# A change to a kernel

A Trainium2 kernel in raw Bass. Each change is traced through the code before it is run; then its result is given, and at the end why.

## The inputs

From the reference program:

~~~python
kernel_name = 'mk_macaron_d1_jaxref_r8_4761d8'
_drawn_inputs = setup_inputs
def setup_inputs(seed: int=0):
    np.random.seed(seed)
    _w = jnp.asarray
    def _L0_attn_setup():
        import jax, jax.numpy as jnp
        import numpy as np
        B, S, D = (2, 256, 256)
        H = 16
        HD = D // H
        key = jax.random.key(seed)
        ks = jax.random.split(key, 6)
        s = 1.0 / np.sqrt(D)
        return {'inputs': jax.random.normal(ks[0], (B, S, D), dtype=jnp.float32), 'w_q': jax.random.normal(ks[1], (D, D), dtype=jnp.float32) * s, 'w_k': jax.random.normal(ks[2], (D, D), dtype=jnp.float32) * s, 'w_v': jax.random.normal(ks[3], (D, D), dtype=jnp.float32) * s, 'w_o': jax.random.normal(ks[4], (D, D), dtype=jnp.float32) * s, 'b_o': jax.random.normal(ks[5], (D,), dtype=jnp.float32) * 0.02}
    _L0_attn_in = _L0_attn_setup()
    def _L0_ffn_setup():
        import jax, jax.numpy as jnp
        import numpy as np
        NUM_EXPERTS = 8
        TOP_K = 2
        key = jax.random.key(seed)
        ks = jax.random.split(key, 5)
        B, L, D, H = (2, 256, 256, 512)
        return {'layer_input': jax.random.normal(ks[0], (B, L, D), jnp.float32), 'router_weight': jax.random.normal(ks[1], (NUM_EXPERTS, D), jnp.float32) * 0.02, 'w_in': jax.random.normal(ks[2], (NUM_EXPERTS, 2 * H, D), jnp.float32) * 0.02, 'w_out': jax.random.normal(ks[3], (NUM_EXPERTS, D, H), jnp.float32) * 0.02, 'bias': jax.random.normal(ks[4], (D,), jnp.float32) * 0.02}
    _L0_ffn_in = _L0_ffn_setup()
    _d = {'L0_attn_inputs': _L0_attn_in['inputs'], 'L0_attn_w_q': _L0_attn_in['w_q'], 'L0_attn_w_k': _L0_attn_in['w_k'], 'L0_attn_w_v': _L0_attn_in['w_v'], 'L0_attn_w_o': _L0_attn_in['w_o'], 'L0_attn_b_o': _L0_attn_in['b_o'], 'L0_ffn_router_weight': _L0_ffn_in['router_weight'], 'L0_ffn_w_in': _L0_ffn_in['w_in'], 'L0_ffn_w_out': _L0_ffn_in['w_out'], 'L0_ffn_bias': _L0_ffn_in['bias']}
    _x0 = _d['L0_attn_inputs']
    _d['L0_attn_inputs'] = jax.random.normal(jax.random.fold_in(jax.random.key(seed), 1), (4, 256, 256), dtype=_x0.dtype)
    del _x0
    return _d
def setup_inputs(seed=0):
    import zlib
    import numpy as np
    out = dict(_drawn_inputs(seed))
    spreads = {}
    factors = {'L0_attn_b_o': 2.732,
     'L0_ffn_router_weight': 3.912,
     'L0_ffn_w_in': 3.387,
     'L0_ffn_w_out': 3.394}
    for name, (base, spread) in spreads.items():
        noise = np.random.default_rng([zlib.crc32(name.encode()), seed]).standard_normal(out[name].shape)
        drawn = base * np.exp(spread * noise) if base else spread * noise
        out[name] = jnp.asarray(drawn.astype(out[name].dtype))
    for name, factor in factors.items():
        out[name] = (out[name] * factor).astype(out[name].dtype)
    return out
~~~

## The kernel

This version passes the check below. Parts that the changes do not touch are left out, as marked.

~~~python
from contextlib import ExitStack
import numpy as np
import concourse.bass as bass
from concourse import mybir
ALU = mybir.AluOpType
ACT = mybir.ActivationFunctionType
F32 = mybir.dt.float32
F16 = mybir.dt.float16
BF16 = mybir.dt.bfloat16
I32 = mybir.dt.int32
U32 = mybir.dt.uint32
F32R = mybir.dt.float32r
AX_X = mybir.AxisListType.X
P = 128
BATCH, SEQ, D = 4, 256, 256
T = BATCH * SEQ
TILES = T // P
DK = D // P
E, TOPK, H = 8, 2, 512
HK = H // P
HEADS, HD = 16, 16
HPC = P // HD
HPAIRS = HEADS // 2
CPAIRS = HPC // 2
SLAG = 2
# ... lines 26 to 32 left out
DVE_ROWS = tuple(tuple((i, k) for i in range(T // P // 2) for k in range(TOPK) if (i, k) not in rows) for rows in PE_ROWS)
PAIRS = TOPK * TILES
NEG = -1.0e30
AHEAD = 4
FULL = TOPK * T // P
PEELED = 7
LOOPED = (BLOCKS - 2 - PEELED) // 2
AFTER = PEELED + 2 * LOOPED
EARLY = 3
CONSTS = 24
# ... lines 43 to 49 stand in the diff
GROUPS = (range(0, TILES // 2), range(TILES // 2, TILES - 2), range(TILES - 2, TILES))
LBANK = (3, 7, 2)
OBANK = (7, 4)
CHUNK_STEP = (0, 3)
SUM_STEP, OUT_STEP = 5, 6
# ... lines 55 to 61 stand in the diff
WARM_FINISH = (3, 2, 1)
TPAIRS = TILES // 2
EPS = 1e-5
def build(nc, x_in, wq_in, wk_in, wv_in, wo_in, bo_in, wr_in, win_in, wout_in, bias_in, out):
    with ExitStack() as ctx:
        def sb(name, shape, dt=F32):
            return ctx.enter_context(nc.sbuf_tensor(name, shape, dt))
        def sem(name):
            return ctx.enter_context(nc.semaphore(name))
        bank = [ctx.enter_context(nc.psum_tensor(f"bank{i}", [P, 512], F32)) for i in range(8)]
# ... lines 72 to 80 left out
        with ExitStack() as room:
            def room_sb(name, shape, dt=F32):
                return room.enter_context(nc.sbuf_tensor(name, shape, dt))
            v = room_sb("v", [P, TILES, HEADS, 3 * HD], BF16)
            v_rest = [room_sb(f"v_rest{u}", [P, HEADS, HD]) for u in range(VSLOTS)]
            with ExitStack() as inner_room:
                k_head = [inner_room.enter_context(nc.sbuf_tensor(f"k_head{u}", [P, 2, 2, SEQ], F32R)) for u in range(KSLOTS)]
            xnT_late = room_sb("xnT_late", [P, DK, T])
            wq, wk, wv, wo = [room_sb(name, [P, DK, D]) for name in ("wq", "wk", "wv", "wo")]
        w_out = sb("w_out", [P, E, HK, D])
        ctxT = wv
        xT_hi = [sb(f"xT_hi{u}", [P, DK, P], F32R) for u in range(2)]
# ... lines 93 to 103 stand in the diff
            room_sb("block_place", [P, 2 * 2 * D + 2 * H])
            gT_hi = room_sb("gT_hi", [P, HK, P], F32R)
            gT_lo = room_sb("gT_lo", [P, HK, P], F32R)
            wo_hi = [room_sb(f"wo_hi{u}", [P, HK, D], F32R) for u in range(2)]
            wo_lo = room_sb("wo_lo", [P, HK, D], F32R)
            gated_last = [room_sb(f"gated_last{part}", [P, D], F32R) for part in range(2)]
        with ExitStack() as room:
            gated_before = [room_sb("gated_before0", [P, D], F32R), room_sb("y_place", [P, D]),
                            room_sb("gated_before1", [P, D], F32R)]
# ... lines 113 to 127 left out
        row_hot, at_hot = view(arena, at, [PAIRS, P], F16)
        blk_hot, at_hot = view(arena, at_hot, [PAIRS, BLOCKS + 1], F16)
        blk_pair, at_hot = view(arena, at_hot, [PAIRS, BLOCKS + 1], F16)
# ... lines 131 to 143 left out
        ident = sb("ident", [P, P])
        ident_b = sb("ident_b", [P, P], BF16)
        neg_mask = sb("neg_mask", [P, P], BF16)
        before = sb("before", [P, P], F16)
        ones = sb("ones", [P, P], F16)
# ... lines 149 to 152 left out
        row_nos = sb("row_nos", [P, P], F16)
        blk_nos = sb("blk_nos", [P, BLOCKS + 1], F16)
        pair_id = sb("pair_id", [P, PAIRS, 2], F16)
# ... lines 156 to 166 left out
        chosen = sb("chosen", [P, TILES, E], F16)
# ... lines 168 to 185 left out
        row_twice = sb("row_twice", [P, PAIRS, 2], F16)
        block_twice = sb("block_twice", [P, PAIRS, 2], F16)
# ... lines 188 to 195 left out
        neg_max = [sb(f"neg_max{u}", [P, 2, 2]) for u in range(2)]
        row_sum = placed[:, :, :, :].rearrange("p k i e -> p (k i e)")\
            .rearrange("p (b q h) -> p b q h", b=BATCH, q=2)
# ... lines 199 to 261 left out
        v_rest_ready = sem("v_rest_ready")
        v_second_ready = sem("v_second_ready")
        v_ready = sem("v_ready")
        qk_done = sem("qk_done")
        qk_hi_ready = sem("qk_hi_ready")
        k_hi_ready = sem("k_hi_ready")
        k_lo_ready = sem("k_lo_ready")
        qk_ready = sem("qk_ready")
        k_head_ready = sem("k_head_ready")
        tail_scored = sem("tail_scored")
        head_scored = sem("head_scored")
        tail_max_done = sem("tail_max_done")
# ... lines 274 to 282 stand in the diff
        ctx_ready = sem("ctx_ready")
        ctxT_done = sem("ctxT_done")
        ctxT_ready = sem("ctxT_ready")
        o_done = sem("o_done")
        attn_added = sem("attn_added")
        stats_done = sem("stats_done")
        block = ctx.enter_context(nc.Block())
        def logits_bank(t):
            return bank[LBANK[[t in tiles for tiles in GROUPS].index(True)]]
        def after_first(f, j, n):
            return f or not isinstance(j, int) or j >= n
        def y_bank(j):
            return 1 if isinstance(j, int) and j == BLOCKS - 1 else 6
        def reach(eng, signal, count):
            if not isinstance(count, int) or count > 0:
                eng.wait_ge(signal, count)
        def sweep(eng, step):
            step(0, False, True)
            with eng.Fori(1, BATCH) as b:
                step(b, True, True)
            step(BATCH, True, False)
        def steps_of(new):
            return range(HPAIRS if new else SUM_STEP)
        def divide(eng, b):
            eng.wait_ge(inv_ready, b)
            eng.wait_ge(ctx_summed, b * 2)
            for qt in range(2):
                ins = eng.tensor_tensor(ctxv[:, qt, :, :], ctxv[:, qt, :, :],
                                        bc(inv_sum[:, qt, :], 2, [P, HEADS, HD]), ALU.mult)
# ... lines 312 to 320 left out
        def _(sp):
            for i in range(TPAIRS):
                rows = slice(2 * i, 2 * i + 2)
                sp.dma_start(x[:, rows, :], x_rows[:, rows, :]).then_inc(x_loaded[i], 16)
            sp.dma_start(wr[:, :, :], wr_in.rearrange("(k p) e -> p k e", p=P)).then_inc(router_loaded, 16)
            def load_w_out(e):
                sp.dma_start(w_out[:, e, :, :], wout_in[e].rearrange("(k p) n -> p k n", p=P)).then_inc(wout_loaded[e], 16)
            def pass_on_w_out():
                for e in range(E):
                    sp.wait_ge(wout_loaded[e], 32)
                    sp.sem_inc(wout_ready)
            def load_w_in(e):
                sp.dma_start(w_raw[:, e, :, :], win_in[e].rearrange("(k p) n -> p k n", p=P)).then_inc(win_loaded[e], 16)
# ... lines 334 to 336 left out
            load_w_out(1)
            load_w_in(EARLY)
            for parity in range(2):
                sp.wait_ge(gathered[parity], 16)
            load_w_out(2)
            for e in range(EARLY + 1, E):
                load_w_in(e)
                load_w_out(e - 1)
                sp.wait_ge(win_loaded[e - 1], 16)
# ... lines 346 to 353 stand in the diff
                            sp.wait_ge(gathered[0], 16 * (EVEN + 1))
                            sp.wait_ge(gathered[1], 16 * (ODD + 1))
                        load_w_out(e)
                    pass_on_w_out()
                sp.wait_ge(slots_ready, f + 1)
                sp.dma_start(gate_rows, gate[:, :, :]).then_inc(gates_stored, 16)
                sp.wait_ge(rows_zeroed, 16 * LAST * (f + 1))
                sp.wait_ge(scattered[0], 16 * S_EVEN * (f + 1))
                sp.wait_ge(scattered[1], 16 * S_ODD * (f + 1))
                for i in range(TPAIRS):
                    two = slice(2 * i, 2 * i + 2)
                    sp.dma_start(y_in[:, :, two, :], y_rows[:, :, two, :]).then_inc(y_loaded[i], 16)
                if f == 0:
                    sp.wait_ge(wo_lo_ready, BLOCKS)
                    for dst, src in ((wq, wq_in), (wk, wk_in), (wv, wv_in), (wo, wo_in)):
                        sp.dma_start(dst[:, :, :], src.rearrange("(k p) n -> p k n", p=P)).then_inc(attn_w_loaded, 16)
            for i in range(0, TILES, 2):
                sp.wait_ge(x_added, TILES + i + 2)
                sp.dma_start(out_rows[:, i:i + 2, :], x[:, i:i + 2, :]).then_inc(out_stored, 16)
            sp.wait_ge(out_stored, 16 * TPAIRS)
        @block.gpsimd
        def _(pool):
# ... lines 376 to 380 left out
            def iota(t, pattern, base, mult):
                then(pool.iota(t, pattern, base=base, channel_multiplier=mult, allow_small_or_imprecise_dtypes=True))
            def select(t, pattern, base, mult, op, fill):
                then(pool.affine_select(out=t, in_=t, pattern=pattern, compare_op=op, fill=fill, base=base,
                                        channel_multiplier=mult))
            def inverse_root(phase, first=0, pairs=1):
                pool.wait_ge(var_ready, TPAIRS * phase + first + pairs)
                some = slice(2 * first, 2 * (first + pairs))
                pool.tensor_tensor(rstd[:, some], var_eps[:, some], minus_half[:, some], ALU.pow).then_inc(rstd_ready, pairs)
            then(pool.memset(ones[:, :], 1.0))
            then(pool.memset(ident[:, :], 0.0))
            select(ident[:, :], [[-1, P]], 0, 1, ALU.not_equal, 1.0)
# ... lines 393 to 406 left out
            then(pool.tensor_scalar(tile_edge[:, :], tile_edge[:, :], 1.0 / TILES, None, ALU.mult))
# ... lines 408 to 414 left out
            then(pool.tensor_copy(ident_b[:, :], ident[:, :]))
            then(pool.memset(head_mask[:, :], 1.0))
            select(head_mask[:, :], [[-HD, HPC]], 0, 1, ALU.is_ge, 0.0)
            select(head_mask[:, :], [[HD, HPC]], HD - 1, -1, ALU.is_ge, 0.0)
            assert steps[0] == CONSTS
            def add_bias(phase, b, first=0, pairs=TPAIRS):
                pool.wait_ge(xn_ready, TILES * phase + 2 * (first + pairs))
                rows = x[:, 2 * first:2 * (first + pairs), :]
                pool.tensor_tensor(rows, rows, bc(b[:, :], 1, [P, 2 * pairs, D]), ALU.add).then_inc(bias_added, pairs)
# ... lines 424 to 454 left out
            def ffn(f):
# ... lines 456 to 465 left out
                for j in range(SCATTERED):
# ... lines 467 to 471 left out
                    elif j == SCATTERED // 2 + 2:
                        pool.wait_ge(gates_gathered, 16 * LAST * (f + 1))
                        pool.tensor_tensor(slot_gate[:, :], slot_gate[:, :], live[:, :], ALU.mult).then_inc(slot_gate_ready, 1)
# ... lines 475 to 509 left out
        def _(act):
            def turn_out(phase, pairs=range(TPAIRS)):
                to = xnT_late if phase == 2 else xnT
# ... lines 513 to 523 left out
            def split_high(e, half):
                act.wait_ge(win_loaded[e], 16)
                act.activation(w_hi[:, e, half, :], w_raw[:, e, half, :], ACT.Copy).then_inc(w_hi_ready, 1)
# ... lines 527 to 543 left out
            def split_out(f, j, u):
# ... lines 545 to 547 left out
                elif isinstance(j, int) and j < E:
# ... lines 549 to 551 left out
                act.activation(wo_hi[u][:, :, :], w_out[:, bass.ds(e, 1), :, :].rearrange("p o c d -> p (o c) d"), ACT.Copy)\
                    .then_inc(wo_hi_ready, 1)
            def copy_y(f, j, u, scatters_before):
                act.wait_ge(y_done, f * BLOCKS + j + 1)
                if not isinstance(scatters_before, int) or scatters_before:
                    act.wait_ge(scattered[u], scatters_before * 16)
                if isinstance(j, int) and j == 1:
                    act.wait_ge(rows_zeroed, 16 * LAST * (f + 1))
                act.activation(y[u][:, :], bank[6][:, 0:D], ACT.Copy).then_inc(y_copied, 1)
            def gate_y(f, j):
# ... lines 562 to 564 left out
                act.activation(gated_rows[k][0][:, :], bank[y_bank(j)][:, 0:D], ACT.Copy, scale=slot_gate[:, k:k + 1])\
                    .then_inc(gated_hi_ready, 1)
            def ffn(f):
                if f == 0:
                    turn_out(0, range(TPAIRS - 1))
                if f:
                    for n, t in enumerate(GROUPS[2]):
                        act.wait_ge(xnT_in_psum, 4 * 2 + TPAIRS + n)
                        act.activation(xnT_late[:, :, t * P:(t + 1) * P],
                                       bank[1 - n][:, 0:D].rearrange("p (k t) -> p k t", k=DK), ACT.Copy).then_inc(xnT_ready, 1)
# ... lines 575 to 584 left out
                act.activation(e1[:, :], gap[:, :], ACT.Exp).then_inc(e1_ready, 1)
# ... lines 586 to 596 left out
                def body(j, u, of_parity, silu_next=True, copy_next=True):
# ... lines 598 to 600 left out
                    splits = f == 0 and isinstance(j, int) and 1 <= j < E - EARLY
# ... lines 602 to 609 left out
                    if isinstance(j, int) and j >= SCATTERED:
# ... lines 611 to 622 left out
            act.activation(e1[:, :], gap[:, :], ACT.Exp)
            turn_out(1, (0,))
            act.wait_ge(x_added, TILES)
            def chunk(b, c):
                act.wait_ge(qk_done, b * DK + (c + 1))
                reach(act, head_scored, b * HPAIRS + (CPAIRS * (c + 1) - HPAIRS))
                act.activation(k_hi[:, c, :], bank[7][:, SEQ:2 * SEQ], ACT.Copy).then_inc(k_hi_ready, 1)
                act.activation(q_hi[c][:, :, :], bank[7][:, 0:SEQ].rearrange("p (q t) -> p q t", q=2), ACT.Copy,
                               scale=1.0 / SEQ ** 0.5).then_inc(qk_hi_ready, 1)
            def exps(b, s, tail):
                g = b * HPAIRS + (s - SLAG)
                p, u = (s - SLAG) % HPAIRS, s % 2
# ... lines 635 to 668 stand in the diff
                        turn_out(1, (1,))
                    if new and s in CHUNK_STEP:
                        chunk(b, CHUNK_STEP.index(s))
                    if old if s < SLAG else new:
                        exps(b, s, False)
                    if not old and s == 0:
                        turn_out(1, (2,))
                    if s in VALUES and not old:
                        first, last = VALUES[s]
                        for t in range(first, last + 1):
                            if t < last:
                                act.wait_ge(v_done, t + 1)
                                act.activation(v[:, t, :, 0:HD],
                                               bank[VBANK[t]][:, 0:D].rearrange("p (h d) -> p h d", h=HEADS),
                                               ACT.Copy).then_inc(v_first_ready, 1)
                            if s == 1 and t == first:
                                turn_out(1, (3,))
                            if t > first:
# ... lines 687 to 694 stand in the diff
                    act.wait_ge(ctxT_done, BATCH + qt)
                    act.activation(ctxT[:, :, qt * P:(qt + 1) * P], bank[OBANK[qt]][:, 0:D].rearrange("p (k t) -> p k t", k=DK),
                                   ACT.Copy, scale=1.0 / P_SCALE).then_inc(ctxT_ready, 1)
                turn_out(2, (2,))
            sweep(act, step)
            finish()
            ffn(1)
            scale_rows(1)
        @block.vector
        def _(dve):
# ... lines 705 to 711 left out
            def measure(phase, i):
                two = slice(2 * i, 2 * i + 2)
# ... lines 714 to 720 left out
            def scale(phase, i):
                to = xn_late if phase == 2 else xn
                dve.wait_ge(rstd_ready, TPAIRS * phase + i + 1)
                for t in (2 * i, 2 * i + 1):
                    dve.tensor_scalar(to[:, t, :], x[:, t, :], mv[:, t, 0:1], rstd[:, t:t + 1], ALU.subtract, ALU.mult)\
                        .then_inc(xn_ready, 1)
            def normalise(phase):
                for i in range(TPAIRS + 1):
                    if i < TPAIRS:
                        measure(phase, i)
                    if i >= 1:
                        scale(phase, i - 1)
            def split_low(e):
                for half in range(DK):
                    dve.wait_ge(w_hi_ready, DK * e + half + 1)
                    dve.tensor_tensor(w_lo[:, e, half, :], w_raw[:, e, half, :], w_hi[:, e, half, :].bitcast(F32),
                                      ALU.subtract).then_inc(w_lo_ready, 1)
# ... lines 738 to 742 left out
            def choose(n, best_at):
                tiles = GROUPS[n]
                dve.wait_ge(route_step, best_at)
                for i in tiles:
                    ins = dve.max_index(best_expert[:, i, :], best[:, i, :], logits_bank(i)[:, i * E:(i + 1) * E])
                then(ins)
                some = slice(tiles[0], tiles[-1] + 1)
                both = [P, TOPK, len(tiles), E]
                return mark(dve.tensor_tensor(choice[:, :, some, :],
                                              best_expert[:, some, 0:TOPK].rearrange("p i k -> p k i").unsqueeze(3).to_broadcast(both),
                                              block_no[:, 0:E].unsqueeze(1).unsqueeze(1).to_broadcast(both), ALU.is_equal))
            def route(f):
# ... lines 755 to 758 left out
                dve.tensor_tensor(gap[:, :], best[:, :, 1], best[:, :, 0], ALU.subtract).then_inc(gap_ready, 1)
                both = [P, TOPK, TILES, E]
# ... lines 761 to 763 left out
                placed_at = mark(dve.tensor_tensor(placed[:, :, :, :], choice[:, :, :, :], bc(ranks, 1, both), ALU.mult))
# ... lines 765 to 774 left out
                over_at = mark(dve.tensor_tensor(over_edge[:, :, :], expert_before[:, :, :],
                                                 bc(n_blocks[:, :], 1, [P, E, E]), ALU.mult))
# ... lines 777 to 783 left out
                def one_hot(to, q, values, numbers):
                    shape = [P, q.stop - q.start, to.shape[2] // 2, 2]
# ... lines 786 to 790 left out
                one_hot(row_hot, slice(0, PAIRS // 2), row_twice, row_nos).then_inc(half_hot, 1)
# ... lines 792 to 805 left out
                dve.tensor_tensor(blk_pair[:, :, :].rearrange("p q (n b) -> p q n b", b=2),
                                  blk_hot[:, :, :].rearrange("p q (n b) -> p q n b", b=2),
                                  bc(pair_id[:, :, :], 2, [P, PAIRS, (BLOCKS + 1) // 2, 2]), ALU.mult).then_inc(hot_ready, 1)
# ... lines 809 to 821 left out
            def weigh_slots(f):
# ... lines 823 to 829 left out
                dve.scalar_tensor_tensor(slot_token[:, :, :], bc(gather_row[:, SCATTERED:BLOCKS], 2, each), 1.0 / TILES,
                                         bc(tile_edge[:, :], 1, each), ALU.mult, ALU.subtract).then_inc(slots_ready, 1)
            def copy_xT_low(f, j, u):
# ... lines 833 to 835 left out
                dve.tensor_tensor(xT_lo[u][:, :, :], bank[5][:, 0:D].rearrange("p (k t) -> p k t", k=DK),
                                  xT_hi[u][:, :, :].bitcast(F32), ALU.subtract).then_inc(xT_lo_ready, 1)
            def expert(j):
                return dve.value_load(block_expert[0:1, bass.ds(j, 1)], min_val=0, max_val=E - 1)
            def split_out_low(f, j, u, e):
# ... lines 841 to 843 left out
                dve.tensor_tensor(wo_lo[:, :, :], w_out[:, bass.ds(e, 1), :, :].rearrange("p o c d -> p (o c) d"),
                                  wo_hi[u][:, :, :].bitcast(F32), ALU.subtract).then_inc(wo_lo_ready, 1)
            def copy_gT_low(f, j):
                dve.wait_ge(gT_hi_ready, f * BLOCKS + j + 1)
                dve.tensor_tensor(gT_lo[:, :, :], bank[4][:, :].rearrange("p (c t) -> p c t", c=HK),
                                  gT_hi[:, :, :].bitcast(F32), ALU.subtract).then_inc(gT_lo_ready, 1)
            def gated(f, j, u):
# ... lines 851 to 854 left out
                dve.tensor_tensor(g[:, :], sa[:, :], bank[2 + u][:, :], ALU.mult).then_inc(g_done, 1)
# ... lines 856 to 861 left out
            def gate_y_low(f, j):
                k = j - SCATTERED
                dve.wait_ge(gated_hi_ready, f * LAST + k + 1)
                dve.scalar_tensor_tensor(gated_rows[k][1][:, :], bank[y_bank(j)][:, 0:D], slot_gate[:, k:k + 1],
                                         gated_rows[k][0][:, :].bitcast(F32), ALU.mult, ALU.subtract).then_inc(gated_lo_ready, 1)
            def add_rows(f, i, k):
# ... lines 868 to 871 left out
                for t in (2 * i, 2 * i + 1):
                    ins = dve.scalar_tensor_tensor(x[:, t, :], y_in[:, k, t, :], gate[:, k, t:t + 1], x[:, t, :],
                                                   ALU.mult, ALU.add)
                ins.then_inc(rows_added, 1)
            def settle(f, i):
                before = [n + 1 for n, (pair, k) in enumerate(DVE_ROWS[f]) if pair == i]
# ... lines 878 to 882 left out
            def settle_all(f):
                settle(f, 0)
                for i in range(TPAIRS):
# ... lines 886 to 894 left out
                    if f == 0:
                        two = slice(2 * i, 2 * i + 2)
# ... lines 897 to 899 left out
                        if i >= 1:
                            scale(1, i - 1)
                        dve.wait_ge(route_step, measured)
                        dve.tensor_scalar(var_eps[:, two], mv[:, two, 1], EPS, None, ALU.add).then_inc(var_ready, 1)
            def ffn(f):
# ... lines 905 to 916 left out
                def body(j, u, gate_next=True, copy_next=True):
# ... lines 918 to 925 left out
                    if f == 0 and isinstance(j, int) and j + EARLY < E:
                        split_low(j + EARLY)
                    if isinstance(j, int) and j == PEELED - 2:
                        weigh_slots(f)
                        add_half_bias(f, 0)
                    if isinstance(j, int) and j == PEELED - 1:
# ... lines 932 to 949 left out
            scale(1, TPAIRS - 1)
            def chunk(b, c):
                dve.wait_ge(qk_hi_ready, b * DK + (c + 1))
                dve.tensor_tensor(k_lo[:, c, :], bank[7][:, SEQ:2 * SEQ], k_hi[:, c, :].bitcast(F32), ALU.subtract)\
                    .then_inc(k_lo_ready, 1)
                dve.scalar_tensor_tensor(q_lo[c][:, :, :], bank[7][:, 0:SEQ].rearrange("p (q t) -> p q t", q=2),
                                         1.0 / SEQ ** 0.5, q_hi[c][:, :, :].bitcast(F32),
                                         ALU.mult, ALU.subtract).then_inc(qk_ready, 1)
            def maxima(b, s, tail):
                g = b * HPAIRS + (s - SLAG)
                u = s % 2
                if tail:
                    dve.wait_ge(tail_scored, g + 1)
                    reach(dve, tail_probs_ready, g * 2 - 2)
                    dve.tensor_reduce(neg_max[u][:, 1, :], bank[u][:, :].rearrange("p (h k) -> p h k", h=2),
# ... lines 965 to 979 stand in the diff
                for qt in range(2):
                    dve.tensor_reduce(ctxv[:, qt, :, :], bank[5 + qt][:, :].rearrange("p (h w d) -> p h d w", w=2, d=HD),
                                      AX_X, ALU.add).then_inc(ctx_summed, 1)
                dve.reciprocal(inv_sum[:, :, :], sums).then_inc(inv_ready, 1)
            def add_attention(b):
                dve.wait_ge(o_done, b)
                rows = x[:, bass.ds(b * 2 - 2, 2), :]
                dve.tensor_tensor(rows, rows, bank[7][:, :].rearrange("p (q d) -> p q d", q=2), ALU.add)\
                    .then_inc(attn_added, 1)
            def measure_batch(b):
                dve.wait_ge(attn_added, b + 2)
# ... lines 991 to 993 left out
            def sum_up(first, pairs):
                dve.wait_ge(stats_done, first + pairs)
                tiles = slice(2 * first, 2 * (first + pairs))
                for t in range(2 * first, 2 * (first + pairs)):
                    ins = dve.bn_aggr(mv[:, t, :], stats[:, t, :])
                then(ins)
                dve.tensor_scalar(var_eps[:, tiles], mv[:, tiles, 1], EPS, None, ALU.add).then_inc(var_ready, pairs)
            def step(b, old, new):
                for s in steps_of(new):
                    if old and s == SUM_STEP:
# ... lines 1004 to 1017 stand in the diff
                    if not new and s == 1:
                        measure_batch(2)
                        sum_up(0, BATCH - 1)
                    if not new and s == 2:
                        scale(2, 0)
                        scale(2, 1)
                    if s in VALUES and not old:
                        for t in range(*VALUES[s]):
                            dve.wait_ge(v_first_ready, t + 1)
                            reach(dve, v_ready, t + 1 - VSLOTS)
                            dve.tensor_tensor(v_rest[t % VSLOTS][:, :, :],
                                              bank[VBANK[t]][:, 0:D].rearrange("p (h d) -> p h d", h=HEADS),
                                              v[:, t, :, 0:HD], ALU.subtract).then_inc(v_rest_ready, 1)
                    if s in THIRDS and not old:
                        for t in range(*THIRDS[s]):
                            dve.wait_ge(v_second_ready, t + 1)
                            dve.tensor_tensor(v[:, t, :, 2 * HD:3 * HD], v_rest[t % VSLOTS][:, :, :], v[:, t, :, HD:2 * HD],
                                              ALU.subtract).then_inc(v_ready, 1)
                    if s == OUT_STEP + 1:
                        if old:
                            add_attention(b)
                        else:
                            dve.wait_ge(bias_added, 2 * TPAIRS)
                            dve.sem_inc(attn_added, 1)
            def finish():
                dve.wait_ge(pv_done, BATCH * HEADS)
                for qt in range(2):
                    dve.tensor_reduce(ctxv[:, qt, :, :], bank[5 + qt][:, :].rearrange("p (h w d) -> p h d w", w=2, d=HD),
                                      AX_X, ALU.add).then_inc(ctx_summed, 1)
                    if qt == 0:
                        dve.reciprocal(inv_sum[:, :, :], row_sum[:, BATCH - 1, :, :]).then_inc(inv_ready, 1)
                        dve.wait_ge(inv_ready, BATCH)
                    dve.wait_ge(ctx_summed, 2 * (BATCH - 1) + qt + 1)
                    dve.tensor_tensor(ctxv[:, qt, :, :], ctxv[:, qt, :, :], bc(inv_sum[:, qt, :], 2, [P, HEADS, HD]), ALU.mult)\
                        .then_inc(ctx_ready, 1)
                scale(2, 2)
                for qt, t in enumerate(GROUPS[2]):
                    dve.wait_ge(o_done, BATCH + qt)
                    dve.tensor_tensor(x[:, t, :], x[:, t, :], bank[OBANK[qt]][:, 0:D], ALU.add).then_inc(attn_added, 1)
                    dve.wait_ge(attn_added, BATCH + 1 + qt)
# ... lines 1058 to 1061 left out
                scale(2, TPAIRS - 1)
                choose(0, best_at)
            sweep(dve, step)
# ... lines 1065 to 1067 left out
        def _(pe):
            def warm(n, into=5):
                for _ in range(n):
                    pe.matmul(bank[into][:, :], ones[:, :], bc(ones[:, :], 1, [P, 512 // P, P]), start=True, stop=True)
            def turn(phase, pairs=range(TPAIRS)):
                source = xn_late if phase == 2 else xn
                for pair in pairs:
# ... lines 1075 to 1077 left out
                    for k in range(DK):
                        for i in range(2):
                            at = k * 256 + i * P
                            last = pe.transpose(bank[pair % 2][:, at:at + P], source[:, 2 * pair + i, k * P:(k + 1) * P],
                                                ident[:, :])
                    last.then_inc(xnT_in_psum, 1)
            def score_experts(f, pairs):
                source = xnT_late if f else xnT
                for pair in pairs:
                    pe.wait_ge(xnT_ready, 8 * f + pair + 1)
                    for i in (2 * pair, 2 * pair + 1):
                        for k in range(DK):
                            last = pe.matmul(logits_bank(i)[:, i * E:(i + 1) * E], source[:, k, i * P:(i + 1) * P], wr[:, k, :],
# ... lines 1091 to 1093 left out
            def route(f):
# ... lines 1095 to 1105 left out
                warm(WARM_RANKS[f][0])
# ... lines 1107 to 1182 left out
            def ffn(f):
                if f == 0:
                    for pair in range(TPAIRS):
# ... lines 1186 to 1190 left out
                        warm(WARM_LN[pair])
                    score_experts(0, (TPAIRS - 1,))
                    warm(WARM_LAST[0])
                else:
                    for n, t in enumerate(GROUPS[2]):
                        pe.wait_ge(xn_ready, TILES * 2 + t + 1)
                        pe.wait_ge(xnT_ready, 4 * 2 + 2 + n)
                        for k in range(DK):
                            last = pe.transpose(bank[1 - n][:, k * P:(k + 1) * P], xn_late[:, t, k * P:(k + 1) * P], ident[:, :])
                        last.then_inc(xnT_in_psum, 1)
                    warm(WARM_FINISH[2])
                    for n, t in enumerate(GROUPS[2]):
# ... lines 1203 to 1207 left out
                    warm(WARM_LAST[1])
                route(f)
                pe.wait_ge(plan_ready, f + 1)
                warm(WARM_PLAN[f])
                base = (EVEN * f, ODD * f)
                turn_block(f, 0, 0, base[0] + 1)
                warm(WARM_TURNED[f], 4)
# ... lines 1215 to 1218 left out
                second = expert(1)
                project(f, 1, 1, 0, second)
                turn_gated(f, 0, 0)
                project(f, 1, 1, 1, second)
# ... lines 1223 to 1244 left out
            warm(WARM_START)
            ffn(0)
            warm(WARM_TURN[0], 4)
            turn(1, (0,))
            warm(WARM_TURN[1], 4)
            pe.wait_ge(attn_w_loaded, 64)
            pe.wait_ge(xnT_ready, TPAIRS + 1)
            def chunk(b, c):
                if c:
                    pe.wait_ge(qk_ready, b * DK + c)
                else:
                    reach(pe, attn_added, b)
                for w, to in ((wq, 0), (wk, SEQ)):
                    for k in range(DK):
                        last = pe.matmul(bank[7][:, to:to + SEQ], w[:, k, c * P:(c + 1) * P], xnT[:, k, bass.ds(b * SEQ, SEQ)],
                                         start=(k == 0), stop=(k == DK - 1))
                last.then_inc(qk_done, 1)
            def values(first, last):
                for t in range(first, last):
                    reach(pe, v_rest_ready, t - 1 if t >= 4 else 0)
                    for k in range(DK):
                        last = pe.matmul(bank[VBANK[t]][:, 0:D], xnT[:, k, t * P:(t + 1) * P], wv[:, k, :],
                                         start=(k == 0), stop=(k == DK - 1))
                    last.then_inc(v_done, 1)
            def scores(b, s, tail):
                g = b * HPAIRS + (s - SLAG)
                c, u = (s - SLAG) % HPAIRS // CPAIRS, s % 2
                keys = k_head[s % KSLOTS]
                mask = bc(neg_mask[:, :], 1, [P, 2, P])
                if tail:
# ... lines 1275 to 1312 stand in the diff
                if new:
                    pe.wait_ge(qk_ready, b * DK + DK)
                for c in range(DK):
                    for qt in range(2):
                        heads = ctxv[:, qt, c * HPC:(c + 1) * HPC, :].rearrange("p h d -> p (h d)")
                        last = pe.transpose(bank[7][:, c * SEQ + qt * P:c * SEQ + (qt + 1) * P], heads, ident[:, :])
                last.then_inc(ctxT_done, 1)
            def project_out(b):
                pe.wait_ge(ctxT_ready, b)
                for qt in range(2):
                    for c in range(DK):
                        last = pe.matmul(bank[7][:, qt * D:(qt + 1) * D], ctxT[:, c, qt * P:(qt + 1) * P], wo[:, c, :],
                                         start=(c == 0), stop=(c == DK - 1))
                last.then_inc(o_done, 1)
            def step(b, old, new):
                for s in steps_of(new):
                    if old and s == OUT_STEP + 1:
# ... lines 1330 to 1348 stand in the diff
                        if s == SLAG + 3:
                            if old:
                                pe.wait_ge(ctx_summed, b * 2)
                            else:
                                pe.wait_ge(v_rest_ready, TILES)
                                pe.wait_ge(v_ready, 2)
                        weigh(b, s)
                    if not old and s == 0:
                        turn(1, (1, 2))
                        pe.wait_ge(xnT_ready, TPAIRS + 2)
                    if not old and s == 1:
# ... lines 1360 to 1363 left out
                    elif s in VALUES and not old:
                        values(*VALUES[s])
                if not old:
                    pe.wait_ge(v_ready, TILES)
            def turn_half(qt):
                pe.wait_ge(ctx_ready, BATCH + qt)
                for c in range(DK):
                    heads = ctxv[:, qt, c * HPC:(c + 1) * HPC, :].rearrange("p h d -> p (h d)")
                    last = pe.transpose(bank[OBANK[qt]][:, c * P:(c + 1) * P], heads, ident[:, :])
                last.then_inc(ctxT_done, 1)
            def project_half(qt):
                pe.wait_ge(ctxT_ready, BATCH + qt)
                for c in range(DK):
                    last = pe.matmul(bank[OBANK[qt]][:, 0:D], ctxT[:, c, qt * P:(qt + 1) * P], wo[:, c, :],
                                     start=(c == 0), stop=(c == DK - 1))
                last.then_inc(o_done, 1)
            def finish():
# ... lines 1381 to 1383 left out
                warm(WARM_FINISH[0])
# ... lines 1385 to 1389 left out
                pe.wait_ge(attn_added, BATCH + 1)
                score_experts(1, (2,))
                warm(WARM_FINISH[1])
            sweep(pe, step)
            finish()
            ffn(1)
def kernel(**inputs):
    import concourse.bacc as bacc
    from concourse.bass_utils import run_bass_kernel_spmd
    def lay(name, turned=False):
        a = np.asarray(inputs[name])
        return np.ascontiguousarray(np.swapaxes(a, -1, -2) if turned else a)
    arrays = {
# ... lines 1403 to 1411 left out
        "bias": lay("L0_ffn_bias"),
# ... lines 1413 to 1415 left out
    out = nc.dram_tensor("out", (BATCH, SEQ, D), F32, kind="ExternalOutput").ap()
    build(nc, *ins, out)
    return run_bass_kernel_spmd(nc, [{f"in_{n}": a for n, a in arrays.items()}], core_ids=[0]).results[0]["out"]
~~~

## The check

Each version is built for the chip and then run in the instruction-level simulator with its race detector on. The run must end, and the outputs must be finite and agree with the reference within bounds. A version can fail by a data race, a semaphore race, a deadlock, NaN or inf, wrong values, a read of memory that it has not written, or a refusal by the build. The simulator fills memory that was never written with NaN and refuses most reads of bytes that still belong to an earlier tile.

## Change 1, to the kernel above

~~~diff
--- before.py
+++ after.py
@@ -43,7 +43,7 @@
 IDENT_CONSTS = 3
 KSLOTS = 2
 P_SCALE = 2.0 ** 15
-VBANK = (6, 4, 5, 3, 5, 6, 5, 6)
+VBANK = (3, 4, 5, 6, 5, 6, 5, 6)
 VALUES = {1: (0, 2), 2: (2, 4), 3: (4, 6), 4: (6, 8)}
 THIRDS = {2: (0, 2), 3: (2, 4), 4: (4, 6), 5: (6, 8)}
 VSLOTS = 4
@@ -55,7 +55,7 @@
 POOL_LEAD = 1
 BIAS_STEP = 4
 WARM_START, WARM_RANKS, WARM_PLAN, WARM_TURNED = 12, ((6, 5), (6, 5)), (10, 8), (4, 4)
-WARM_END = 2
+WARM_END = 6
 WARM_TURN = (5, 3)
 WARM_LN = (5, 2, 1, 0)
 WARM_LAST = (4, 4)
@@ -93,11 +93,10 @@
         xT_lo = [sb(f"xT_lo{u}", [P, DK, P], F32R) for u in range(2)]
         q_hi, q_lo = xT_hi, xT_lo
         with ExitStack() as room:
-            pT_hi = [room_sb(f"pT_hi{u}", [P, 3, P], F16) for u in range(4)]
-            pT_lo = [room_sb(f"pT_lo{u}", [P, 3, P], F16) for u in range(4)]
+            pT = [room_sb(f"pT{u}", [P, 2 * 3 * 2, P], F16) for u in range(2)]
             ctxv = room_sb("ctxv", [P, 2, HEADS, HD])
             room_sb("xnT_place", [P, DK, T])
-            probs = [room_sb(f"probs{u}", [P, 2, 3, P]) for u in range(2)]
+            parts = [room_sb(f"parts{u}", [P, 2, 3 * 2, P], F16) for u in range(2)]
             k_hi = room_sb("k_hi", [P, DK, SEQ], F32R)
             k_lo = room_sb("k_lo", [P, DK, SEQ], F32R)
         with ExitStack() as room:
@@ -274,9 +273,9 @@
         head_max_done = sem("head_max_done")
         head_probs_ready = sem("head_probs_ready")
         tail_probs_ready = sem("tail_probs_ready")
-        probsT_done = sem("probsT_done")
-        pT_hi_ready = sem("pT_hi_ready")
-        pT_lo_ready = sem("pT_lo_ready")
+        high_ready = sem("high_ready")
+        low_ready = sem("low_ready")
+        pT_ready = [sem(f"pT_ready{u}") for u in range(2)]
         pv_done = sem("pv_done")
         inv_ready = sem("inv_ready")
         ctx_summed = sem("ctx_summed")
@@ -346,8 +345,17 @@
             load_w_out(E - 1)
             for dst, src in ((bias_row, bias_in), (bo, bo_in)):
                 sp.dma_start(dst[:, :], src.partition_broadcast(P)).then_inc(bias_loaded, 16)
+            def turn_parts(g):
+                u = g % 2
+                sp.wait_ge(low_ready, g * 2 + 2)
+                if g > 1:
+                    sp.wait_ge(pv_done, g * 2 - 2)
+                sp.dma_start(pT[u][:, :, :], parts[u][:, :, :, :].rearrange("p a t k -> p (a t k)"), transpose=True)\
+                    .then_inc(pT_ready[u], 16)
             for f in range(2):
                 if f:
+                    for g in range(BATCH * HPAIRS):
+                        turn_parts(g)
                     sp.wait_ge(logits_done, 2 * len(GROUPS))
                     for e in range(E):
                         if e == E // 2:
@@ -635,34 +643,36 @@
                 batch = b if s >= SLAG else b - 1
                 if tail:
                     act.wait_ge(tail_max_done, g + 1)
-                    reach(act, probsT_done, g * 2 - 2)
                     for hh in range(2):
                         h = 2 * p + hh
-                        act.activation(probs[u][:, hh, 1:3, :],
-                                       bank[u][:, hh * SEQ:(hh + 1) * SEQ].rearrange("p (k t) -> p k t", k=2), ACT.Exp,
-                                       bias=neg_max[u][:, 1, hh:hh + 1],
+                        keys = bank[u][:, hh * SEQ:(hh + 1) * SEQ]
+                        act.activation(keys, keys, ACT.Exp, bias=neg_max[u][:, 1, hh:hh + 1],
                                        accum_out=row_sum[:, bass.ds(batch, 1), 1, h:h + 1]).then_inc(tail_probs_ready, 1)
                     return
                 act.wait_ge(head_max_done, g + 1)
                 for hh in range(2):
                     h = 2 * p + hh
-                    act.activation(probs[u][:, hh, 0, :], bank[2][:, P * hh:P * (hh + 1)], ACT.Exp,
-                                   bias=neg_max[u][:, 0, hh:hh + 1],
+                    keys = bank[2 + u][:, P * hh:P * (hh + 1)]
+                    act.activation(keys, keys, ACT.Exp, bias=neg_max[u][:, 0, hh:hh + 1],
                                    accum_out=row_sum[:, bass.ds(batch, 1), 0, h:h + 1]).then_inc(head_probs_ready, 1)
             def high(b, s):
                 g = b * HPAIRS + (s - SLAG - 1)
-                for hh in range(2):
-                    act.wait_ge(probsT_done, g * 2 + (hh + 1))
-                    reach(act, pv_done, g * 2 + (hh - 3))
-                    act.activation(pT_hi[(s - 1) % 2 * 2 + hh][:, :, :],
-                                   bank[3 + hh][:, 0:3 * P].rearrange("p (k t) -> p k t", k=3),
-                                   ACT.Copy, scale=P_SCALE).then_inc(pT_hi_ready, 1)
+                u = (s - 1) % 2
+                reach(act, pT_ready[u], b * (16 * HPAIRS // 2) + (s - SLAG - 1) // 2 * 16)
+                act.wait_ge(tail_probs_ready, g * 2 + 2)
+                act.activation(parts[u][:, 0, 0:4, :], bank[u][:, :].rearrange("p (t k) -> p t k", t=4), ACT.Copy,
+                               scale=P_SCALE).then_inc(high_ready, 1)
+                act.wait_ge(head_probs_ready, g * 2 + 2)
+                act.activation(parts[u][:, 0, 4:6, :], bank[2 + u][:, 0:2 * P].rearrange("p (t k) -> p t k", t=2), ACT.Copy,
+                               scale=P_SCALE).then_inc(high_ready, 1)
             def step(b, old, new):
                 for s in steps_of(new):
                     if old and s == OUT_STEP:
                         act.wait_ge(ctxT_done, b)
                         act.activation(ctxT[:, :, :], bank[7][:, :].rearrange("p (k t) -> p k t", k=DK), ACT.Copy,
                                        scale=1.0 / P_SCALE).then_inc(ctxT_ready, 1)
+                    if old if s < SLAG + 1 else new:
+                        high(b, s)
                     if old if s < SLAG else new:
                         exps(b, s, True)
                     if not old and s == 0:
@@ -687,8 +697,6 @@
                                 act.wait_ge(v_rest_ready, t)
                                 act.activation(v[:, t - 1, :, HD:2 * HD], v_rest[(t - 1) % VSLOTS][:, :, :], ACT.Copy)\
                                     .then_inc(v_second_ready, 1)
-                    if old if s < SLAG + 1 else new:
-                        high(b, s)
             def finish():
                 turn_out(2, (0, 1))
                 for qt in range(2):
@@ -965,15 +973,16 @@
                                       AX_X, ALU.max, negate=True).then_inc(tail_max_done, 1)
                 else:
                     dve.wait_ge(head_scored, g + 1)
-                    dve.tensor_reduce(neg_max[u][:, 0, :], bank[2][:, 0:2 * P].rearrange("p (h k) -> p h k", h=2),
+                    dve.tensor_reduce(neg_max[u][:, 0, :], bank[2 + u][:, 0:2 * P].rearrange("p (h k) -> p h k", h=2),
                                       AX_X, ALU.max, negate=True).then_inc(head_max_done, 1)
-            def low(b, s):
-                g = b * HPAIRS + (s - SLAG - 2)
-                for hh in range(2):
-                    u = s % 2 * 2 + hh
-                    dve.wait_ge(pT_hi_ready, g * 2 + (hh + 1))
-                    dve.scalar_tensor_tensor(pT_lo[u][:, :, :], bank[3 + hh][:, 0:3 * P].rearrange("p (k t) -> p k t", k=3),
-                                             P_SCALE, pT_hi[u][:, :, :], ALU.mult, ALU.subtract).then_inc(pT_lo_ready, 1)
+            def low(b, s, tail):
+                g = b * HPAIRS + (s - SLAG - 1)
+                u = (s - 1) % 2
+                tiles = slice(0, 4) if tail else slice(4, 6)
+                source = bank[u][:, :] if tail else bank[2 + u][:, 0:2 * P]
+                dve.wait_ge(high_ready, g * 2 + (1 if tail else 2))
+                dve.scalar_tensor_tensor(parts[u][:, 1, tiles, :], source.rearrange("p (t k) -> p t k", k=P), P_SCALE,
+                                         parts[u][:, 0, tiles, :], ALU.mult, ALU.subtract).then_inc(low_ready, 1)
             def add_up(b):
                 sums = row_sum[:, bass.ds(b - 1, 1), :, :].rearrange("p o q h -> p (o q) h")
                 dve.wait_ge(pv_done, b * HEADS)
@@ -1004,14 +1013,14 @@
                         add_up(b)
                     if old if s < SLAG else new:
                         maxima(b, s, True)
-                    if s in CHUNK_STEP and (old if s < SLAG + 2 else new):
-                        low(b, s)
+                    if old if s < SLAG + 1 else new:
+                        low(b, s, True)
                     if old if s < SLAG else new:
                         maxima(b, s, False)
                     if new and s in CHUNK_STEP:
                         chunk(b, CHUNK_STEP.index(s))
-                    if s not in CHUNK_STEP and (old if s < SLAG + 2 else new):
-                        low(b, s)
+                    if old if s < SLAG + 1 else new:
+                        low(b, s, False)
                     if not new and s == 0:
                         measure_batch(0)
                         measure_batch(1)
@@ -1275,38 +1284,30 @@
                     if (s - SLAG) % CPAIRS == 0:
                         pe.wait_ge(qk_ready, b * DK + (c + 1 - (DK if s < SLAG else 0)))
                     pe.wait_ge(k_head_ready, g + 1)
-                    reach(pe, tail_probs_ready, g * 2 - 2)
+                    reach(pe, low_ready, g * 2 - 3)
                     to = bank[u][:, :].rearrange("p (h k) -> p h k", h=2)
                 else:
-                    reach(pe, head_probs_ready, g * 2)
-                    to = bank[2][:, 0:2 * P].rearrange("p (h k) -> p h k", h=2)
+                    reach(pe, low_ready, g * 2 - 2)
+                    to = bank[2 + u][:, 0:2 * P].rearrange("p (h k) -> p h k", h=2)
                 width = SEQ if tail else P
                 for n, (q, part) in enumerate(((q_hi[c], 0), (q_hi[c], 1), (q_lo[c], 0))):
                     pe.matmul(to, q[:, 1 if tail else 0, :], keys[:, part, :, 0:width], start=(n == 0), stop=False)
                 pe.matmul(to[:, :, width - P:width], ident_b[:, :], mask, start=False, stop=True)\
                     .then_inc(tail_scored if tail else head_scored, 1)
-            def turn_probs(b, s):
-                g = b * HPAIRS + (s - SLAG - 2)
-                for hh in range(2):
-                    pe.wait_ge(head_probs_ready, g * 2 + (hh + 1))
-                    reach(pe, pT_lo_ready, g * 2 + (hh - 1))
-                    for i in range(3):
-                        last = pe.transpose(bank[3 + hh][:, i * P:(i + 1) * P], probs[s % 2][:, hh, i, :], ident[:, :])
-                    last.then_inc(probsT_done, 1)
             def weigh(b, s):
                 g = b * HPAIRS + (s - SLAG - 3)
                 ago = s < SLAG + 3
+                turned = pT[(s - 1) % 2]
+                pe.wait_ge(pT_ready[(s - 1) % 2], b * (16 * HPAIRS // 2) + ((s - SLAG - 3) // 2 + 1) * 16)
                 for hh in range(2):
                     h = 2 * ((s - SLAG - 3) % HPAIRS) + hh
-                    u = (s - 1) % 2 * 2 + hh
-                    pe.wait_ge(pT_lo_ready, g * 2 + (hh + 1))
                     both, second = slice(2 * HD * h, 2 * HD * (h + 1)), slice(2 * HD * h + HD, 2 * HD * (h + 1))
-                    for i, (qt, kt) in enumerate(((0, 0), (1, 0), (1, 1))):
+                    for i, (qt, kt) in ((4 + hh, (0, 0)), (2 * hh, (1, 0)), (2 * hh + 1, (1, 1))):
                         rows = v[:, bass.ds(b * 2 + (kt - 2 * ago), 1), h, :]
                         to = bank[5 + qt]
-                        pe.matmul(to[:, both], pT_hi[u][:, i, :], rows[:, :, 0:2 * HD], start=(kt == 0), stop=False)
-                        pe.matmul(to[:, second], pT_hi[u][:, i, :], rows[:, :, 2 * HD:3 * HD], start=False, stop=False)
-                        last = pe.matmul(to[:, both], pT_lo[u][:, i, :], rows[:, :, 0:2 * HD], start=False, stop=(kt == qt))
+                        pe.matmul(to[:, both], turned[:, i, :], rows[:, :, 0:2 * HD], start=(kt == 0), stop=False)
+                        pe.matmul(to[:, second], turned[:, i, :], rows[:, :, 2 * HD:3 * HD], start=False, stop=False)
+                        last = pe.matmul(to[:, both], turned[:, 6 + i, :], rows[:, :, 0:2 * HD], start=False, stop=(kt == qt))
                     last.then_inc(pv_done, 1)
             def turn_context(b, new):
                 pe.wait_ge(ctx_ready, b)
@@ -1330,19 +1331,17 @@
                         project_out(b)
                     if old if s < SLAG else new:
                         scores(b, s, True)
-                    if old if s < SLAG + 2 else new:
-                        if not old and s == SLAG + 2:
-                            pe.wait_ge(v_rest_ready, VALUES[SLAG][1])
-                        turn_probs(b, s)
-                        if not new and s >= SLAG:
-                            pe.wait_ge(attn_added, BATCH)
-                            warm(WARM_END, 7)
+                    if not new and s >= SLAG:
+                        pe.wait_ge(attn_added, BATCH)
+                        warm(WARM_END, 7)
                     if not new and s == SUM_STEP - 1:
                         turn(2, (0,))
                     if old and s == OUT_STEP:
                         turn_context(b, new)
                     if new and s in CHUNK_STEP:
                         chunk(b, CHUNK_STEP.index(s))
+                    if not old and s == SLAG + 1:
+                        pe.wait_ge(v_rest_ready, 1)
                     if old if s < SLAG else new:
                         scores(b, s, False)
                     if old if s < SLAG + 3 else new:
~~~

### Trace

1. The diff in order.
   - VBANK becomes (3,4,5,6,5,6,5,6). WARM_END goes from 2 to 6.
   - pT_hi/pT_lo (8 tiles) become pT[2], fp16 [P,12,P]. probs (fp32) becomes parts[2], fp16 [P,2,6,P].
   - Semaphores: probsT_done and pT_*_ready go; high_ready, low_ready and pT_ready[2] arrive.
   - SP: turn_parts(g), a DMA transpose parts[u] to pT[u], runs for 32 g at the start of f=1.
   - ACT: Exp in place in banks u and 2+u. high scales into parts[:,0] and moves to the top of the step.
   - DVE: head maxima read bank 2+u; low writes parts[:,1] in two halves.
   - PE: scores wait on low_ready, turn_probs is removed, weigh reads pT, the warm also runs at s=4, and a v_rest_ready wait is added at s=3.

2. Does space move? pT_hi+pT_lo was 8·3·128·2 = 6144 B and pT is 2·12·128·2 = 6144 B. probs was 2·2·3·128·4 = 6144 B and parts is 2·2·6·128·2 = 6144 B. Every offset in the room stays. parts lies at 16384..22528, over wo_hi[1] and wo_lo. Its first writer, ACT, has passed `act.wait_ge(x_added, TILES)`, after the first FFN. pT shares bytes with block_place; the DMA reaches it only after low_ready, which follows that same ACT wait, and SP has itself waited for the scatters.

3. VBANK. t=0 goes to bank 3 and t=1 to bank 4 at s=1; t=2,3 to banks 5,6 at s=2; t=4..7 alternate 5,6. `t - 1 if t >= 4`: t=4 reuses t=2's bank and needs v_rest_ready 3, which is t-1; t=7 reuses t=5's and needs 6. Bank 3 is next written by head scores at s=3 (u=1). The new `pe.wait_ge(v_rest_ready, 1)` stands before that call, and DVE's t=0 subtraction had itself waited for ACT's v_first_ready. Bank 4 has no writer until finish. Banks 5,6 are taken by weigh at s=5 after v_rest_ready TILES. Bank 3's earlier use was in the first FFN, which `act.wait_ge(x_added, TILES)` shows finished. No collision.

4. Score bank reuse. PE tail for g waits low_ready 2g-3. Pair g-2 gives 2(g-2)+1 = 2g-3 for its tail half. Head waits 2g-2, the head half of g-2. low waits high_ready, high waits the in-place Exp, and Exp waits the maxima, so all four readers of the bank are finished. For b=0, g=2 waits 1 and 2; for g=31 the counts are 59 and 60. neg_max[u] tail is guarded by tail_probs_ready 2g-2; its head column by head_scored, behind low_ready of g-2.

5. Same-engine read after write: ACT writes the exponentials and later reads them in high. `act.wait_ge(tail_probs_ready, g * 2 + 2)` and the head equivalent cover the two increments each pair produces. ScalarE may read and write fp32 PSUM. DVE's low takes one PSUM input and one SBUF input, so the single-PSUM-input limit is kept. DVE is ordered behind high_ready 2g+1 or 2g+2.

6. Bank conflict between ACT and DVE? During step s, ACT high reads banks u and 2+u of g=s-3, then Exp works on the other parity. DVE maxima work on the other parity; low on bank u needs high_ready 2g+1, by when ACT has left it for 2+u. Low head needs 2g+2. Each same-bank pair is serialized.

7. The parts slot. high(g) rewrites parts[g%2], last read by DMA g-2. The wait is b·64 + (s-3)//2·16 = 16·(g//2). b=0,s=5: g=2, 16. b=1,s=0: g=5, 64-32 = 32, exactly DMAs 1 and 3. b=4,s=2: g=31, 256-16 = 240, fifteen odd-slot DMAs. DVE's write of parts[:,1] comes behind high_ready and inherits this.

8. The pT slot. SP waits low_ready 2g+2 (both halves of g) and, for g>1, pv_done 2g-2, weigh of g-2 complete. weigh waits b·64 + ((s-5)//2+1)·16 = 16(g//2+1): s=5,b=0 gives 16; b=1,s=0, g=3, gives 64-32 = 32; b=4,s=4, g=31, gives 256. Can two DMAs share one semaphore in flight, the hazard the Trainium skill's DMA page describes? DMA g+2 is issued only after pv_done of g, which follows PE's full wait on DMA g. They never overlap, so the count is unambiguous.

9. The transpose operand. Source is [128,1536] fp16 in SBUF, destination [128,12,128] in SBUF. The DMA page asks for HWDGE, a two-byte dtype, partitions a multiple of 16, 32-byte alignment and an SBUF destination; all are met. All these transposes are issued from SP, one stream. The Trainium skill does not say how the builder shapes a three-dimensional destination; natural block order gives pT[k,j,p] = parts[p,j·128+k].

10. Tile indices. The tail bank is (h, 256 keys), so tiles 2hh+kt; head tiles are 4+hh. weigh uses (4+hh,(0,0)), (2hh,(1,0)), (2hh+1,(1,1)), and the low part is 6+i, matching a=1. Start and stop: bank 5 opens and closes at kt=0; bank 6 opens at kt=0 and closes at kt=1. The three products hi·(hi,mid), hi·third, lo·(hi,mid) remain. Scaling by 2^15 with p ≤ 1 peaks at 32768, finite in fp16. Masked scores give exp = 0.

11. Deadlock? At step s PE needs low of g=s-4, produced in step s-1. ACT high needs DMA of s-5, which needs weigh of s-7, at PE step s-2. weigh(s-5) needs low from step s-2. DVE does low tail between the maxima, and ACT performs high before Exp tail, so high does not depend on this step's scores. The new v_rest wait at s=3 needs DVE step 1 only. SP has nothing else to supply during attention: the attention weights are loaded at the end of f=0, and the w_out reload already sat behind logits_done. No cycle appears.

12. The end. The last sweep runs s=0..4: high/low of g=29,30,31 at s=0,1,2 and weigh 27..31. `turn(2,(0,))` at s=4 writes bank 0, now read longer by low. Its last pair is g=30, and weigh(30) at s=3 waited for its transpose and hence low_ready 62. Bank 1, with g=31, is turned only in finish, after weigh(31). Expert scores into bank 3 in the printed finish path likewise come after the sweep. The extra warm at s=4 writes bank 7 after attn_added BATCH, when nobody holds it. The second FFN's writes over parts come behind pv_done and the context chain, which imply every transpose has landed.

13. Removed waits: each removed wait guarded probs, bank 3/4 transposes or pT halves, all gone; the replacement counts are in steps 4, 7 and 8. Omitted GpSimd lines that guard k_head are not altered by the diff.

14. Weighing. No fault follows from the printed lines. The riskiest new access is the DMA transpose into pT[u] while parts[u] is about to be rewritten; it closes with `reach(act, pT_ready[u], ...)` on one side and `sp.wait_ge(pv_done, g * 2 - 2)` on the other. What remains is the builder's acceptance and block order of the wide transpose. The forecast is a pass.

Verdict before the run: it passes the check (chance of passing: 80 in 100).

### Result

The version passed the check. It also gave the right result on a Trainium2 chip.

## Why change 1 passed

A near version failed with a semaphore race:

~~~text
SemaphoreRace: Activation (I-1402) waits for semaphore $201 pT_ready >= 16, which can be met by SP (I-96) (incremented it to 16) and also by SP (I-98) (incremented it to 32): on hardware the wait may pass after either.
~~~

From that version to this one:

~~~diff
--- before.py
+++ after.py
@@ -276,5 +276,5 @@
         high_ready = sem("high_ready")
         low_ready = sem("low_ready")
-        pT_ready = sem("pT_ready")
+        pT_ready = [sem(f"pT_ready{u}") for u in range(2)]
         pv_done = sem("pv_done")
         inv_ready = sem("inv_ready")
@@ -346,16 +346,15 @@
             for dst, src in ((bias_row, bias_in), (bo, bo_in)):
                 sp.dma_start(dst[:, :], src.partition_broadcast(P)).then_inc(bias_loaded, 16)
-            def turn_parts(b, old, new):
-                for s in steps_of(new):
-                    if old if s < SLAG + 1 else new:
-                        g = b * HPAIRS + (s - SLAG - 1)
-                        u = (s - 1) % 2
-                        sp.wait_ge(low_ready, g * 2 + 2)
-                        reach(sp, pv_done, g * 2 - 2)
-                        sp.dma_start(pT[u][:, :, :], parts[u][:, :, :, :].rearrange("p a t k -> p (a t k)"), transpose=True)\
-                            .then_inc(pT_ready, 16)
+            def turn_parts(g):
+                u = g % 2
+                sp.wait_ge(low_ready, g * 2 + 2)
+                if g > 1:
+                    sp.wait_ge(pv_done, g * 2 - 2)
+                sp.dma_start(pT[u][:, :, :], parts[u][:, :, :, :].rearrange("p a t k -> p (a t k)"), transpose=True)\
+                    .then_inc(pT_ready[u], 16)
             for f in range(2):
                 if f:
-                    sweep(sp, turn_parts)
+                    for g in range(BATCH * HPAIRS):
+                        turn_parts(g)
                     sp.wait_ge(logits_done, 2 * len(GROUPS))
                     for e in range(E):
@@ -660,5 +659,5 @@
                 g = b * HPAIRS + (s - SLAG - 1)
                 u = (s - 1) % 2
-                reach(act, pT_ready, 16 * (g - 1) if isinstance(g, int) else g * 16 - 16)
+                reach(act, pT_ready[u], b * (16 * HPAIRS // 2) + (s - SLAG - 1) // 2 * 16)
                 act.wait_ge(tail_probs_ready, g * 2 + 2)
                 act.activation(parts[u][:, 0, 0:4, :], bank[u][:, :].rearrange("p (t k) -> p t k", t=4), ACT.Copy,
@@ -1300,5 +1299,5 @@
                 ago = s < SLAG + 3
                 turned = pT[(s - 1) % 2]
-                pe.wait_ge(pT_ready, g * 16 + 16)
+                pe.wait_ge(pT_ready[(s - 1) % 2], b * (16 * HPAIRS // 2) + ((s - SLAG - 3) // 2 + 1) * 16)
                 for hh in range(2):
                     h = 2 * ((s - SLAG - 3) % HPAIRS) + hh
~~~

The change could most easily have broken in counting transposes that are in flight together. DMA 0 waits for `low_ready` 2 and DMA 1 for 4. For neither does `if g > 1:` add a wait for `pv_done`, so both may be outstanding.

In the near version both incremented one `pT_ready`. The ACT wait for 16 in the message is likely `high` at g=2, where `16 * (g - 1)` is 16, and the SP pair is likely DMAs 0 and 1. The message states the rule: either increment may meet the wait. The Trainium skill's DMA page adds that completions of two DMAs sharing a semaphore can mix before either has fully landed.

Here `pT_ready = [sem(f"pT_ready{u}") for u in range(2)]` gives each slot its own count. Within a slot, DMA g+2 waits `pv_done` 2g+2, after weigh(g), whose PE wait took DMA g's full 16(g//2+1). ACT's wait for 16(g//2) in high(g) is also safe. The next increment on that semaphore is DMA g, which needs `low_ready` 2g+2 and therefore high(g). Both waits therefore come before the next increment, and parts and pT are protected in both directions.

The trace in hindsight. The forecast was right. Step 8 decided it, with the slot counts of step 7. It put the shared-semaphore question and closed it through `pv_done`, though it left out that DMA g follows ACT's wait in high(g).

Step 13 is false: "each removed wait guarded probs, bank 3/4 transposes or pT halves, all gone". The removed `reach(pe, tail_probs_ready, g * 2 - 2)` and `reach(pe, head_probs_ready, g * 2)` guarded score banks, which remain. Waits on `low_ready` replace them, as step 4 recounts.

Step 12 rested on left-out lines of `finish` for bank 1 and for the expert scores in bank 3. It is false where it places the bank 3 scores "in the printed finish path": the printed call there, `score_experts(1, (2,))`, covers tiles 4 and 5, which `LBANK` puts in bank 7. The result settles step 9's doubt: the build accepts the three-dimensional transpose destination, and its block order gives right values in the simulator and on the chip.

To carry over. When a double-buffered DMA stream counts completions for waits on other engines, check whether two of its DMAs can be in flight on one semaphore. With one semaphore per slot, check for every wait that the slot's next increment is ordered after that wait or after the increments that it counted.
